# A change to a kernel

A Trainium2 kernel in raw Bass. Each change is traced through the code before it is run; then its result is given, and at the end why.

## The inputs

From the reference program:

~~~python
kernel_name = 'mk_prb_d1_jaxref_r4_7ad9c8'
~~~

The reference program's inputs, by name, type and shape:

~~~text
L0_attn_x: float32 [4, 1024, 256]
L0_attn_qkv_w: float32 [256, 768]
L0_attn_qkv_b: float32 [768]
L0_attn_rq_w: float32 [256, 64]
L0_attn_rq_b: float32 [64]
L0_attn_rkv_w: float32 [256, 128]
L0_attn_rkv_b: float32 [128]
L0_attn_rout_w: float32 [64, 256]
L0_attn_rout_b: float32 [256]
L0_attn_out_w: float32 [256, 256]
L0_attn_out_b: float32 [256]
L0_attn_gl_w: float32 [16, 1]
L0_attn_gr_w: float32 [16, 1]
L0_ffn_gate_w: float32 [64, 256]
L0_ffn_gate_bias: float32 [64]
L0_ffn_We_gate: float32 [64, 256, 128]
L0_ffn_We_up: float32 [64, 256, 128]
L0_ffn_We_down: float32 [64, 128, 256]
L0_ffn_Ws_gate: float32 [256, 128]
L0_ffn_Ws_up: float32 [256, 128]
L0_ffn_Ws_down: float32 [128, 256]
~~~

## The kernel

This version passes the check below. Parts that the changes do not touch are left out, as marked.

~~~python
from contextlib import ExitStack
import concourse.bass as bass
import concourse.mybir as mybir
from concourse.alu_op_type import AluOpType as ALU
ACT = mybir.ActivationFunctionType
AX_X = mybir.AxisListType.X
F32 = mybir.dt.float32
I32 = mybir.dt.int32
U32 = mybir.dt.uint32
BF16 = mybir.dt.bfloat16
P = 128
B, S, D = 4, 1024, 256
T = B * S
NB = T // P
BPS = S // P
DC = D // P
H, HD = 16, 16
HPC = P // HD
NPAIR = H // 2
LD, LH = 64, 4
LHD = LD // LH
VA = HD + 2
UQ = P // 2
WIN = P + UQ
PV = 4 * VA
NLAT = 64
CH = S // NLAT
LPB = P // CH
PPC = NPAIR // DC
E, F, K = 64, 128, 8
G, TG = 8, 4
EPG = E // G
SCALE = 2.5
TILES = (T * K + E * (P - 1)) // P // 4 * 4 + 4
# ... lines 35 to 41 stand in the diff
HALF = NB // 2
MIX = 5
QT = -(-TILES // P)
RING = 8
WE = 3 * D
# ... lines 47 to 53 stand in the diff
SCATTER_HALVES = 30
FILL = 3e38
EPS = 1e-5
NEG = -1e30
FLOOR = -1e20
TINY = 1e-30
def build(nc, A, out):
    with ExitStack() as ctx:
        def sb(name, shape, dt=F32):
            return ctx.enter_context(nc.sbuf_tensor(name, shape, dt))
        def ps(name, shape):
            return ctx.enter_context(nc.psum_tensor(name, shape, F32))
        def sem(name):
            return ctx.enter_context(nc.semaphore(name))
        x_all = sb("x_all", [P, NB, D])
# ... lines 69 to 87 left out
        ident = sb("ident", [P, P])
# ... lines 89 to 99 left out
        shared_mem = sb("shared_mem", [P, 5 * NB * E])
        table = lambda n: shared_mem[:, n * NB * E:(n + 1) * NB * E].rearrange("p (t e) -> p t e", t=NB)
        ra_t, rb_t, scores_t, sc_t = (table(n) for n in (0, 1, 3, 4))
        assert RING * WE <= 3 * NB * E
        ring_gu = shared_mem[:, 0:RING * 2 * D].rearrange("p (r c n) -> p r c n", r=RING, c=DC)
        ring_d = shared_mem[:, RING * 2 * D:RING * WE].rearrange("p (r n) -> p r n", r=RING)
        rows_in = shared_mem[:, 0:ROWS * K * D].rearrange("p (j k d) -> p j k d", j=ROWS, k=K)
        gbias = sb("gbias", [P, E])
        before = sb("before", [P, P], BF16)
# ... lines 109 to 121 stand in the diff
        total_row = sb("total_row", [1, 1], I32)
        sel_b = sb("sel_b", [P, NB, E], BF16)
# ... lines 124 to 136 stand in the diff
        qz = sb("qz", [P, DC, 2, HPC, UQ])
        kT = sb("kT", [P, DC, 2 * P])
        va = sb("va", [P, 2, H, VA])
        v_mid = sb("v_mid", [P, NPAIR, PV])
        oa = sb("oa", [P, H, VA])
# ... lines 142 to 148 left out
        sm_mem = sb("sm", [P, 8 * D])
        nmax = sb("nmax", [P, 4, 2])
        pr_mem = sb("pr", [P, 8 * D])
# ... lines 152 to 167 left out
        met = sb("met", [1, 4])
        rec = sb("rec", [P, H])
        zl = sb("zl", [P, H])
        z = sb("z", [P, H])
        tz = sb("tz", [P, H])
# ... lines 173 to 184 stand in the diff
        zeros = wt[1][:].rearrange("p a c n -> p (a c n)")
        xn_st = sm_mem[:].rearrange("p (j d) -> p j d", j=XN)
        mixedT = sb("mixedT", [P, DC, P])
        tg = sb("tg", [F, P])
        sg = sb("sg", [F, P])
        hs = sb("hs", [F, P])
        first_row = tg
        hsT = sb("hsT", [F, P])
# ... lines 193 to 196 left out
        psM = ps("psM", [P, 512])
        psO = ps("psO", [P, 512])
# ... lines 199 to 247 left out
        masked = sem("masked")
        probs = sem("probs")
        probs_turned = sem("probs_turned")
# ... lines 251 to 275 left out
        acc_done = sem("acc_done")
        stored = sem("stored")
        blocks_begun = sem("blocks_begun")
        cleared = sem("cleared")
# ... lines 280 to 284 left out
        sel_ready = sem("sel_ready")
# ... lines 286 to 291 left out
        tiles_ready = sem("tiles_ready")
        experts_known = sem("experts_known")
        words_ready = sem("words_ready")
        ranks_kept = sem("ranks_kept")
        scatter_in = [sem(f"scatter_in{j}") for j in range(2)]
# ... lines 297 to 302 stand in the diff
        xs_turned = sem("xs_turned")
        xsT_ready = sem("xsT_ready")
        wt_ready = sem("wt_ready")
        gu_ready = sem("gu_ready")
        silu_ready = sem("silu_ready")
        h_ready = sem("h_ready")
        y_kept = sem("y_kept")
        y_out = [sem(f"y_out{j}") for j in range(YS)]
        idx_ready = sem("idx_ready")
        rows_ready = [sem(f"rows_ready{j}") for j in range(ROWS)]
        rows_landed = sem("rows_landed")
# ... lines 314 to 324 stand in the diff
        col = lambda b, n: b.rearrange("(c p) -> p c", p=n)
        W_ALL = 16 * 20
        block = ctx.enter_context(nc.Block())
        @block.sync
        def _(sp):
            def load_x(n):
                t = slice(n * PER, (n + 1) * PER)
                sp.dma_start(x_all[:, t, :], xt[:, t, :]).then_inc(x_in[n], 16)
            load_x(0)
            sp.dma_start(gate_rows, A["L0_ffn_gate_w"]).then_inc(gate_in, 16)
# ... lines 335 to 337 left out
            with nc.allow_non_contiguous_dma("biases, one value a partition"):
                sp.dma_start(gbias[:], spread(A["L0_ffn_gate_bias"])).then_inc(gate_in, 16)
                for dst, src in (
# ... lines 341 to 358 left out
                    (gr[:], spread(A["L0_attn_gr_w"].rearrange("d a -> (d a)"))),
                ):
                    sp.dma_start(dst, src).then_inc(w_in, 16)
                sp.wait_ge(wrout_cleared, 1)
                sp.dma_start(wrout[LD:LD + 1, 0:D], A["L0_attn_rout_b"].rearrange("(a d) -> a d", a=1)).then_inc(w_in, 16)
            for i in range(NB):
                sp.wait_ge(xn_staged, i + 1)
                sp.dma_start(xn_tiles[i], xn_st[:, i % XN, :]).then_inc(xn_out[i % XN], 16)
            sp.wait_ge(tiles_ready, 1)
            with nc.allow_non_contiguous_dma("a column to a row"):
                for q in range(QT):
                    sp.dma_start(expert_row[0:1, q * P:(q + 1) * P], tile_ei[:, q:q + 1]).then_inc(experts_known, 16)
# ... lines 371 to 377 stand in the diff
            for j in range(2):
                stage_scatter(j, 0, True)
            sp.wait_ge(zeros_ready, 1)
            sp.wait_ge(tails_cleared, 16 * (E // EPD))
# ... lines 382 to 393 stand in the diff
            with sp.Fori(RING + 1, NB // 2) as g:
                for j in range(2):
# ... lines 396 to 427 stand in the diff
            steps = 0
            def after(ins):
                nonlocal steps
                steps += 1
                ins.then_inc(pool_order, 1)
                pool.wait_ge(pool_order, steps)
            def fill(v, value, tests):
                for pattern, base, mult, op in tests:
                    after(nc.gpsimd.affine_select(out=v, in_=v, compare_op=op, fill=value, base=base,
                                                  pattern=pattern, channel_multiplier=mult))
# ... lines 438 to 442 left out
            pool.sem_inc(ident_ready, 1)
            nc.gpsimd.memset(zeros, 0.0).then_inc(zeros_ready, 1)
# ... lines 445 to 448 left out
            pool.sem_inc(chunk_ready, 1)
# ... lines 450 to 455 left out
            after(nc.gpsimd.memset(first_row[0:1, :], 1.0))
            for g in range(G):
                after(nc.gpsimd.memset(small[:, 1, :].rearrange("p (t g) -> p t g", g=G)[:, :, g:g + 1], float(G - 1 - g)))
            after(nc.gpsimd.memset(small[:, 3, :], 0.0))
            after(nc.gpsimd.iota(tile_no_i[:], pattern=[[P, QT]], base=0, channel_multiplier=1))
# ... lines 461 to 466 stand in the diff
            fill(own_head[:], 0.0, [([[-HD, HPC]], 0, 1, ALU.is_ge), ([[HD, HPC]], HD - 1, -1, ALU.is_ge)])
            after(nc.gpsimd.memset(rk_head[:], LHD ** -0.5))
            fill(rk_head[:], 0.0, [([[-LHD, LH]], 0, 1, ALU.is_ge), ([[LHD, LH]], LHD - 1, -1, ALU.is_ge)])
            units = lambda x: x.rearrange("p (u t) -> p u t", u=2)
            second = gate_mul[:, 0:2 * WIN]
            for rows_of, shift in ((masks[:, 1, :], 0), (second, UQ)):
                after(nc.gpsimd.memset(rows_of, 0.0))
                fill(units(rows_of), NEG, [([[0, 2], [1, WIN]], shift, -1, ALU.is_ge), ([[0, 2], [-1, WIN]], P - 1 - shift, 1, ALU.is_ge)])
                fill(units(rows_of)[:, 0, :], NEG, [([[1, WIN]], -1 - shift, 1, ALU.is_ge)])
# ... lines 476 to 491 left out
            nc.gpsimd.tensor_tensor(brkz[:], rk_head[:], brk[:].broadcast_to([P, LH]), ALU.mult).then_inc(consts, 1)
# ... lines 493 to 504 left out
            gate_column(wv[:, :, :, HD].rearrange("p c h -> p (c h)"), pr_mem[:, 0:2 * D], gl, DC * H)
            gate_column(bv[:, :, HD], bv_in, gl, H)
            gate_column(wrout[:, D:D + H], wrout[:, 0:D], gr, H)
            pool.sem_inc(gate_cols, 1)
            with pool.Fori(0, NB // 2) as g:
                for j in range(2):
                    i = g * 2 + j
                    pool.wait_ge(xn_staged, i + 1)
                    pool.wait_ge(consts, 1)
                    nc.gpsimd.tensor_tensor(x_all[:, i, :], x_all[:, i, :], bout[:], ALU.add).then_inc(x_biased, 1)
# ... lines 515 to 531 stand in the diff
                    if not first or turned > 0:
                        pool.wait_ge(probs_turned, pairs + turned)
                        pool.sem_inc(blocks_begun, 1)
                elif not first or multiplied > 0:
                    pool.wait_ge(pv_pair, pairs + multiplied)
                    pool.sem_inc(blocks_begun, 1)
            def scatter(j, g, first=False, last=False):
                i = ROWS * g + j
                if not last:
# ... lines 541 to 547 stand in the diff
                    n = j * K + k
                    at = n * SCATTER_HALVES // (ROWS * K)
                    if at != (n - 1) * SCATTER_HALVES // (ROWS * K):
                        pace(at, g * (SCATTER_HALVES // 2), isinstance(g, int) and g == 0)
# ... lines 552 to 558 stand in the diff
                pool.indirect_dma_start(by_tail, bass.IndirectOffsetOnAxis(ap=tail_idx[:, n:n + 1], axis=0),
                                        tail_zeros, None).then_inc(tails_cleared, 16)
            pool.wait_ge(slots_ready, 1)
            pool.wait_ge(tails_cleared, 16 * (E // EPD))
            stage_indices(0, 0, 0)
            for j in range(ROWS):
                scatter(j, 0, first=j < 3)
            with pool.Fori(1, NB // ROWS - 1) as g:
                for j in range(ROWS):
# ... lines 568 to 627 stand in the diff
            pe.wait_ge(gate_in, 32)
            pe.wait_ge(ident_ready, 1)
            for c in range(DC):
                last = nc.tensor.transpose(psM[:, c * E:(c + 1) * E], gate_rows[:, c * P:(c + 1) * P], ident[0:E, 0:E])
# ... lines 632 to 667 left out
            def sum_chunks(m):
                pe.wait_ge(rkv_kept, m + 1)
                for n in range(2):
                    b, t = divmod(2 * m + n, BPS)
                    at = NLAT - LPB - LPB * t
# ... lines 673 to 685 left out
            pe.wait_ge(sel_ready, 1)
# ... lines 687 to 713 left out
            def project_v(i, nth):
                if nth > 1:
                    pe.wait_ge(acc_done, i - 1)
# ... lines 717 to 731 left out
            def turn_mixed(i, live):
# ... lines 733 to 736 left out
                else:
                    pe.wait_ge(acc_done, i)
# ... lines 739 to 748 left out
            def scores(i, p, nth):
# ... lines 750 to 754 left out
                if p >= 2 or nth:
                    pe.wait_ge(masked, 2 * (n - 1))
# ... lines 757 to 763 left out
            def turn_probs(i, p, nth):
                n = i * NPAIR + p
                pe.wait_ge(probs, 2 * n + 2)
# ... lines 767 to 771 left out
                last.then_inc(probs_turned, 1)
# ... lines 773 to 784 left out
            def latent_scores(i, nth):
# ... lines 786 to 788 left out
                mm(psM[:, 0:LH * NLAT], rqT[:], rkz[:, :, batch(i), :].rearrange("p h b n -> p h (b n)"), start=True, stop=True).then_inc(lat_s, 1)
# ... lines 790 to 801 left out
            def latent_out_turn(i):
                pe.wait_ge(lat_kept, i + 1)
                nc.tensor.transpose(psM[:, 0:P], lat[:], ident[:]).then_inc(lat_oT, 1)
            def latent_project(i):
                pe.wait_ge(latT_ready, i + 1)
                mm(psM[:, D - H:2 * D], latT[:], wrout[:], start=True, stop=True).then_inc(remote_ready, 1)
# ... lines 808 to 839 left out
            def attention(start):
# ... lines 841 to 846 left out
                with pe.Fori(start + 2, start + HALF - 1) as i:
                    body(i, 2)
                body(start + HALF - 1, 2, ahead=False)
                body(start + HALF, 2, live=False)
                out_project(start + HALF - 1)
            def turn_tiles(j, u, turn, first):
                pe.wait_ge(xs_in[j], 16 * (turn + 1))
                if not first:
                    pe.wait_ge(xsT_ready, u - 1)
# ... lines 856 to 862 stand in the diff
                return word % E, word // E
            def gate_up(j, u, first):
                if not first:
                    pe.wait_ge(h_ready, u - 1)
                pe.wait_ge(xsT_ready, u + 1)
                pe.wait_ge(wt_ready, u + 1)
                for a in range(2):
                    for n in range(2):
                        for c in range(DC):
                            last = mm(psS[:, j % 2, (2 * a + n) * P:(2 * a + n + 1) * P], wt[j % 2][:, a, c, n * F:(n + 1) * F],
                                      xsT[:, j % 2, a, c, :], start=(c == 0), stop=(c == DC - 1))
                last.then_inc(gu_ready, 1)
            def down(j, u, experts, first):
                pe.wait_ge(h_ready, u + 1)
                if not first:
                    pe.wait_ge(y_kept, u - 1)
# ... lines 879 to 881 left out
                last.then_inc(pairs_done, 1)
# ... lines 883 to 907 left out
            pe.sem_inc(pairs_done, 1)
# ... lines 909 to 911 left out
        def _(act):
# ... lines 913 to 924 left out
            nc.scalar.copy(gateT[:].rearrange("p c e -> p (c e)"), psM[:, 0:DC * E]).then_inc(gw_ready, 1)
# ... lines 926 to 937 left out
            for m in range(NB // 2):
# ... lines 939 to 941 left out
                nc.scalar.copy(rkv_rows[:, m % 2, :], (psT[:, 1, 0:2 * P], psM[:, 0:2 * P])[m % 2]).then_inc(rkv_kept, 1)
            act.wait_ge(lat_summed, NB // 2)
            nc.scalar.copy(lat_rows, psO[:]).then_inc(lat_rows_kept, 1)
# ... lines 945 to 949 left out
            def shift_k(i, c):
                act.wait_ge(s_ready, NPAIR * (i - 1) + PPC * (c + 1))
# ... lines 952 to 962 left out
            def stage(i, nth):
                if nth:
                    act.wait_ge(sh_ready, i)
                nc.scalar.copy(xTs[:], xT_all[:, bass.ds(i, 1), :, :].rearrange("p a c t -> p (a c) t")).then_inc(xT_staged, 1)
            def shift_v(i, c):
                act.wait_ge(pv_pair, NPAIR * (i - 1) + PPC * (c + 1))
# ... lines 969 to 977 left out
            def keep_oa(i, c, nth):
                act.wait_ge(pv_pair, NPAIR * i + PPC * (c + 1))
                if nth:
                    act.wait_ge(mix_steps, MIX * i)
                for u in range(2):
                    for b in range(2):
                        r = slice(b * UQ, (b + 1) * UQ)
                        src = (psO[:], psT[:, 1, :])[c][r, 0:PPC * PV].rearrange("p (n w) -> p n w", n=PPC)
                        at = (2 * u + b) * VA
                        last = nc.scalar.copy(oa[u * UQ:(u + 1) * UQ, c * HPC + b:(c + 1) * HPC:2, :], src[:, :, at:at + VA])
                last.then_inc(o_kept, 1)
            def keep_remote(i, nth):
# ... lines 990 to 992 left out
                nc.scalar.copy(remote_z[:], psM[:, D - H:2 * D]).then_inc(remote_kept, 1)
# ... lines 994 to 1006 left out
            def exps(i, p, nth):
                n = i * NPAIR + p
                if p >= 4 or nth:
                    act.wait_ge(probs_turned, n - 3)
                for par in range(2):
                    act.wait_ge(masked, 2 * n + par + 1)
                    nc.scalar.activation(pr[:, p % 4, par, :], sm[:, p % 4, par, :], ACT.Exp,
                                         bias=nmax[:, p % 4, par:par + 1], scale=-1.0).then_inc(probs, 1)
            def keep_prT(i, p, nth):
                n = i * NPAIR + p
                act.wait_ge(probs_turned, n + 1)
# ... lines 1018 to 1025 left out
            def keep_lprT(i):
                act.wait_ge(lat_turned, i + 1)
                nc.scalar.copy(lprT[:].rearrange("p a t -> p (a t)"), psM[:, 0:2 * P]).then_inc(lprT_ready, 1)
            def keep_latT(i):
                act.wait_ge(lat_oT, i + 1)
                nc.scalar.copy(latT[:], psM[:, 0:P]).then_inc(latT_ready, 1)
# ... lines 1032 to 1093 left out
            def keep_tiles(j, u, first):
                act.wait_ge(xs_turned, u + 1)
                if not first:
                    act.wait_ge(gu_ready, u - 1)
                nc.scalar.copy(xsT[:, j % 2].rearrange("p a c t -> p (a c t)"), psT[:, j % 2, :]).then_inc(xsT_ready, 1)
            def silu(j, u, first):
                act.wait_ge(gu_ready, u + 1)
                if not first:
# ... lines 1102 to 1104 left out
            def keep_weights(j, u, first):
                if not first:
                    act.wait_ge(gu_ready, u - 1)
                for a in range(2):
                    e = act.value_load(expert_row[0:1, bass.ds(2 * u + a, 1)], min_val=0, max_val=E - 1)
# ... lines 1110 to 1124 stand in the diff
                    step(j, 0, j, False)
                with act.Fori(1, PAIRS // XS - 1) as g:
# ... lines 1127 to 1137 stand in the diff
            attention(HALF)
        @block.vector
        def _(dve):
            v = nc.vector
            def measure(n):
                t = slice(n * PER, (n + 1) * PER)
                dve.wait_ge(x_in[n], 16)
                for i in range(n * PER, (n + 1) * PER):
                    v.bn_stats(stats[:, i, :], x_all[:, i, :]).then_inc(stats_done, 1)
                dve.wait_ge(stats_done, (n + 1) * PER)
                v.tensor_tensor(mean[:, t], stats[:, t, 1], stats[:, t, 4], ALU.add).then_inc(mv_done, 1)
                v.tensor_tensor(mdif[:, t], stats[:, t, 1], stats[:, t, 4], ALU.subtract).then_inc(mv_done, 1)
                v.tensor_tensor(var[:, t], stats[:, t, 2], stats[:, t, 5], ALU.add).then_inc(mv_done, 1)
                dve.wait_ge(mv_done, 7 * n + 3)
                v.tensor_scalar(mean[:, t], mean[:, t], 0.5, None, ALU.mult).then_inc(mv_done, 1)
                v.tensor_tensor(mdif[:, t], mdif[:, t], mdif[:, t], ALU.mult).then_inc(mv_done, 1)
                v.tensor_scalar(var[:, t], var[:, t], 1.0 / D, None, ALU.mult).then_inc(mv_done, 1)
                dve.wait_ge(mv_done, 7 * n + 6)
                v.scalar_tensor_tensor(var[:, t], mdif[:, t], 0.25, var[:, t], ALU.mult, ALU.add).then_inc(mv_done, 1)
            def normalise(n):
# ... lines 1158 to 1161 left out
                for i in range(n * PER, (n + 1) * PER):
# ... lines 1163 to 1165 left out
                    v.tensor_scalar(xn_st[:, i % XN, :], x_all[:, i, :], mean[:, i:i + 1], rstd[:, i:i + 1],
                                    ALU.subtract, ALU.mult).then_inc(xn_staged, 1)
            def keep_biased(n):
                dve.wait_ge(score_ready, n + 1)
                t = slice(n * PER, (n + 1) * PER)
                v.tensor_tensor(sc_t[:, t, :], scores_t[:, t, :], gbias[:].unsqueeze(1).broadcast_to([P, PER, E]),
                                ALU.add).then_inc(scores_kept, 1)
# ... lines 1173 to 1225 left out
            for d in range(1, G):
                tt(lost[:, :, d:G], lost[:, :, d:G], beats(d)[:, :, 0:G - d], ALU.add).then_inc(group_steps, 1)
                tt(won[:, :, 0:G - d], won[:, :, 0:G - d], beats(d)[:, :, 0:G - d], ALU.add).then_inc(group_steps, 1)
# ... lines 1229 to 1238 left out
            for par in range(2):
                r = slice(par * NLAT, (par + 1) * NLAT)
                tt(rv[r, :, par::2, 0:LHD],
                   psO[r, :].rearrange("p (b w h d) -> p b w h d", b=B, w=2, h=LH)[:, :, 1, par::2, :],
                   bcast(brv[r, :].rearrange("p (h d) -> p h d", h=LH)[:, par::2, :], B, 1), ALU.add).then_inc(rk_kept, 1)
# ... lines 1244 to 1246 left out
            tt(sel_b[:], ra_t, rb_t, ALU.not_equal).then_inc(sel_ready, 1)
# ... lines 1248 to 1250 left out
            n_e, base, e_a, e_b, e_c, e_d = (per_e[:, n, :] for n in range(6))
# ... lines 1252 to 1262 left out
            ts(base, base, float(P), 1.0, ALU.mult, ALU.add).then_inc(bases_ready, 1)
# ... lines 1264 to 1290 left out
            def stage_mask(i, blk, nth):
# ... lines 1292 to 1294 left out
                if nth:
                    dve.wait_ge(masked, 2 * NPAIR * i)
                v.tensor_copy(mask, masks[:, bass.ds(which, 1), :].rearrange("p a t -> p (a t)")).then_inc(masks_staged, 1)
# ... lines 1298 to 1301 left out
            def mix_sums(i):
                dve.wait_ge(o_kept, DC * (i + 1))
                at = mix_step(v.tensor_scalar(den1[:], oa[:, :, VA - 1], TINY, None, ALU.max), i, 1)
                dve.wait_ge(mix_steps, at)
                at = mix_step(v.reciprocal(rec[:], den1[:]), i, 2)
                dve.wait_ge(mix_steps, at)
                mix_step(v.tensor_tensor(zl[:], oa[:, :, HD], rec[:], ALU.mult), i, 3)
                at = mix_step(v.tensor_tensor(local, oa[:, :, 0:HD], bcast(rec[:], HD, 2), ALU.mult), i, 4)
                dve.wait_ge(mix_steps, at)
                dve.wait_ge(remote_kept, i + 1)
                v.tensor_tensor(z[:], zl[:], remote_z[:, D:D + H], ALU.add).then_inc(z_ready, 1)
                mix_step(v.tensor_tensor(dif[:], local, remote, ALU.subtract), i, 5)
            def mix(i):
                dve.wait_ge(tz_ready, i + 1)
                dve.wait_ge(mix_steps, i * MIX + 5)
                v.scalar_tensor_tensor(dif[:], bcast(tz[:], HD, 2), 1.0, dif[:], ALU.add, ALU.mult).then_inc(gdif_ready, 1)
                dve.wait_ge(gdif_ready, i + 1)
                v.scalar_tensor_tensor(mixed, dif[:], 0.5, remote, ALU.mult, ALU.add).then_inc(mixed_ready, 1)
            def keep_q(i, c, nth):
                dve.wait_ge(q_staged, DC * i + c + 1)
                if nth:
                    dve.wait_ge(s_ready, NPAIR * (i - 1) + PPC * (c + 1))
                v.tensor_tensor(qz[:, c, :, :, :], bcast(qT[:, c, :].rearrange("p (u t) -> p u t", u=2), HPC, 2),
                                bcast(bcast(own_head[:], UQ, 2), 2, 1), ALU.mult).then_inc(q_kept, 1)
            def keep_v(i, c, nth):
# ... lines 1327 to 1330 left out
                v.tensor_tensor(va[:, 1, heads, 0:HD + 1], psV[:, 0:D + H].rearrange("p (h d) -> p h d", h=H)[:, heads, :],
                                bv[:, heads, :], ALU.add).then_inc(v_kept, 1)
            def keep_rq(i, nth):
                if nth:
                    dve.wait_ge(lat_s, i)
                v.tensor_scalar(rqT[:], psV[:, D + H:D + H + P], brq[:], None, ALU.add).then_inc(rq_kept, 1)
            def latent_max(i, blk):
# ... lines 1338 to 1341 left out
                v.tensor_tensor(lsm, psM[:, 0:LH * NLAT].rearrange("p (h n) -> p h n", h=LH), bcast(lat_wide[:, bass.ds(seen, NLAT)], LH, 1),
                                ALU.add).then_inc(lat_steps, 1)
# ... lines 1344 to 1346 left out
                v.scalar_tensor_tensor(lneg, bcast(lmax[:], NLAT, 2), FLOOR, lsm, ALU.max, ALU.subtract).then_inc(lat_neg, 1)
            def latent_out(i):
# ... lines 1349 to 1354 left out
                v.tensor_tensor(lat[:, 0:LD].rearrange("p (h d) -> p h d", h=LH), lo[:, :, 0:LHD], bcast(lrec[:], LHD, 2),
                                ALU.mult).then_inc(lat_kept, 1)
            def keep_shared(i, nth):
                dve.wait_ge(tg_ready, i + 1)
                v.scalar_tensor_tensor(sg[:], tg[:], 1.0, psQ[:, 0:P], ALU.add, ALU.mult).then_inc(sh_steps, 1)
# ... lines 1360 to 1362 left out
                v.scalar_tensor_tensor(hs[:], sg[:], 0.5, psQ[:, P:2 * P], ALU.mult, ALU.mult).then_inc(hs_ready, 1)
            def accumulate(i):
                dve.wait_ge(out_ready, i + 1)
                v.tensor_tensor(x_all[:, i, :], psV[:, D:2 * D], x_all[:, i, :], ALU.add).then_inc(acc_done, 1)
            def mask_pair(i, p, nth):
                n = i * NPAIR + p
                dve.wait_ge(s_ready, n + 1)
                if p >= 4 or nth:
                    dve.wait_ge(probs, 2 * (n - 3))
                v.memset(met[:, p % 4:p % 4 + 1], 0.0)
                for u in range(2):
                    v.tensor_tensor_reduce(sm[:, p % 4, u, :], psS[:, p % 2, u * WIN:(u + 1) * WIN],
                                           mask[:, u * WIN:(u + 1) * WIN], -1.0, -FLOOR, ALU.add, ALU.min,
                                           nmax[:, p % 4, u:u + 1]).then_inc(masked, 1)
            def body(i, blk, nth, live=True, tail=True, ahead=True, last_tail=True, combining=False, closing=False):
                if live:
                    stage_mask(i, blk, nth)
                for s in range(NPAIR):
                    if live:
                        mask_pair(i, s, nth)
                    if closing and s in (1, 2, 5, 7):
                        n = (1, 2, 5, 7).index(s)
                        if n == 0:
                            dve.wait_ge(acc_done, NB - 1)
# ... lines 1387 to 1411 left out
            def add_row(i, n):
                combine(2 * (i - HALF - 1) + n // K, 2 * ((i + 1) % 2) + n // K, (n % K,))
            def combine(t, j, terms):
                for k in terms:
                    if k == 0:
                        dve.wait_ge(rows_landed, t + 1)
                    else:
                        dve.wait_ge(combine_steps, (K - 1) * t + k)
                    row = rows_in[:, bass.ds(j, 1), k, :].rearrange("p a d -> p (a d)")
                    ins = v.scalar_tensor_tensor(x_all[:, t, :], row, w8[:, t, k:k + 1], x_all[:, t, :], ALU.mult, ALU.add)
# ... lines 1422 to 1431 stand in the diff
                with dve.Fori(start + 2, start + HALF - 1) as i:
                    body(i, i % BPS, 2, combining=combining)
                body(start + HALF - 1, BPS - 1, 2, ahead=False, combining=combining)
                body(start + HALF, None, 2, live=False, closing=combining)
                if combining:
                    dve.wait_ge(combined, NB)
                accumulate(start + HALF - 1)
            def make_h(j, u, first):
                dve.wait_ge(silu_ready, u + 1)
                if not first:
# ... lines 1442 to 1457 stand in the diff
                v.scalar_tensor_tensor(pair_row[:], by_pair[:, :, 1], float(E), by_pair[:, :, 0], ALU.mult, ALU.add).then_inc(words_ready, 1)
                for j in range(XS):
                    step(j, 0, j)
                with dve.Fori(1, NB + 1) as g:
                    for j in range(XS):
                        step(j, g, MANY)
                        slot_weights(g - 1, j % 2, range(2 * j, 2 * j + 2))
# ... lines 1465 to 1471 stand in the diff
            dve.wait_ge(pv_pair, HALF * NPAIR)
            experts()
            then(v.tensor_reduce(wsum[:], w8[:], AX_X, ALU.add))
            then(ts(wsum[:], wsum[:], 1e-20, None, ALU.add))
            then(v.reciprocal(wsum[:], wsum[:]))
            then(ts(wsum[:], wsum[:], SCALE, None, ALU.mult))
            tt(w8[:], w8[:], bcast(wsum[:], K, 2), ALU.mult).then_inc(weights_kept, 1)
            dve.wait_ge(weights_kept, 1)
            attention(HALF, True)
# ... lines 1481 to 1497 left out
~~~

## The check

Each version is built for the chip and then run in the instruction-level simulator with its race detector on. The run must end, and the outputs must be finite and agree with the reference within bounds. A version can fail by a data race, a semaphore race, a deadlock, NaN or inf, wrong values, a read of memory that it has not written, or a refusal by the build. The simulator fills memory that was never written with NaN and refuses most reads of bytes that still belong to an earlier tile.

## Change 1, to the kernel above

~~~diff
--- before.py
+++ after.py
@@ -35,7 +35,9 @@
 SLOTS = TILES * P
 PAIRS = TILES // 2
 PE_ROUND = 8
-XS, YS = 4, 2
+XS, YS = 4, 4
+ROW = 272
+META = K + 1
 NX = 4
 XN = 8
 PER = NB // NX
@@ -47,7 +49,7 @@
 ROWS = 4
 ROUND = 2.0 ** 23
 MANY = 9
-ZROWS = 4
+ZROWS = 2
 TROWS = 8
 TBLK = P // TROWS
 EPD = P // TBLK
@@ -109,13 +111,20 @@
         ones = sb("ones", [P, P], BF16)
         small = sb("small", [P, 4, NB * G])
         top8 = sb("top8", [P, NB, K])
-        slot8 = sb("slot8", [P, NB, K])
+        meta = sb("meta", [P, NB, META])
+        slot8 = meta[:, :, 0:K]
+        row_at = sb("row_at", [P, 1])
+        own_slot = sb("own_slot", [P, 2, 2])
+        nth_slot = sb("nth_slot", [P, K])
+        row_nth = sb("row_nth", [P, 2])
+        row_idx = sb("row_idx", [P, YS, 2], U32)
+        nth_parts = sb("nth_parts", [P, 2, K])
         slot_idx = sb("slot_idx", [P, NB, K], U32)
         w8 = sb("w8", [P, NB, K])
         wsum = sb("wsum", [P, NB])
         rkv_rows = table(2).rearrange("p t e -> p (t e)")[:, 0:4 * P].rearrange("p (j n) -> p j n", j=2)
         lat_rows = table(2).rearrange("p t e -> p (t e)")[:, 4 * P:8 * P]
-        tail_zeros = table(2).rearrange("p t e -> p (t e)")[:, 0:TROWS * D]
+        tail_zeros = shared_mem[:, 3 * NB * E - TROWS * ROW:3 * NB * E]
         tail_at = sb("tail_at", [P, EPD])
         tail_own = sb("tail_own", [P, EPD])
         tail_idx = sb("tail_idx", [P, E // EPD], U32)
@@ -124,13 +133,12 @@
         per_e = sb("per_e", [P, 6, E])
         tile_no_i = sb("tile_no_i", [P, QT], I32)
         tile_no = sb("tile_no", [P, QT])
-        tile_cmp = sb("tile_cmp", [P, QT, E])
         tile_e = sb("tile_e", [P, QT])
         tile_ei = sb("tile_ei", [P, QT], I32)
         expert_row = sb("expert_row", [1, QT * P], I32)
         pair_row = sb("pair_row", [1, QT * P // 2], I32)
         ends_row = sb("ends_row", [1, E], I32)
-        x_out_st = sb("x_out_st", [P, 2, D])
+        x_out_st = sb("x_out_st", [P, 2, ROW])
         idx_st = sb("idx_st", [P, ROWS, K], U32)
         xTs = sb("xTs", [P, DC, P])
         qT = sb("qT", [P, DC, P])
@@ -173,12 +181,17 @@
         dif = sb("dif", [P, H, HD])
         gate_rows = dif[0:E].rearrange("p h d -> p (h d)")
         rc_t = sm_mem[:].rearrange("p (t e) -> p t e", e=E)
+        tile_cmp = sm_mem[:, 0:QT * E].rearrange("p (q e) -> p q e", e=E)
         wv_in = pr_mem[:, 0:2 * D].rearrange("p (c n) -> p c n", c=DC)
         bv_in = pr_mem[:, 2 * D:3 * D]
         gate_mul = pr_mem[:, 3 * D:5 * D]
-        xs = pr_mem[:, 0:XS * 2 * D].rearrange("p (j a d) -> p j a d", j=XS, a=2)
-        ys = sm_mem[:, 0:YS * 2 * D].rearrange("p (j a d) -> p j a d", j=YS, a=2)
-        xsT = sm_mem[:, YS * 2 * D:(YS + 2) * 2 * D].rearrange("p (j a c t) -> p j a c t", j=2, a=2, c=DC)
+        more_mem = qz[:].rearrange("p c u h t -> p (c u h t)")
+        xs = [m.rearrange("p (a d) -> p a d", a=2) for m in
+              [pr_mem[:, n * 2 * ROW:(n + 1) * 2 * ROW] for n in range(XS - 1)] + [more_mem[:, 0:2 * ROW]]]
+        ys = [m.rearrange("p (a d) -> p a d", a=2) for m in
+              [sm_mem[:, n * 2 * D:(n + 1) * 2 * D] for n in range(2)] +
+              [more_mem[:, 2 * ROW + n * 2 * D:2 * ROW + (n + 1) * 2 * D] for n in range(2)]]
+        xsT = sm_mem[:, 4 * D:8 * D].rearrange("p (j a c t) -> p j a c t", j=2, a=2, c=DC)
         sgT, hT = (prT_mem[:, n * 4 * P:(n + 1) * 4 * P].rearrange("p (j a t) -> p j a t", j=2, a=2)
                    for n in range(2))
         wt = [sb(f"wt{n}", [P, 2, DC, 2 * F]) for n in range(2)]
@@ -297,6 +310,8 @@
         scattered = [sem(f"scattered{j}") for j in range(2)]
         first_weights = sem("first_weights")
         weights_in = [sem(f"weights_in{j}") for j in range(2)]
+        row_meta = sem("row_meta")
+        row_steps = sem("row_steps")
         experts_ready = sem("experts_ready")
         pairs_done = sem("pairs_done")
         xs_in = [sem(f"xs_in{j}") for j in range(XS)]
@@ -314,11 +329,11 @@
         weights_kept = sem("weights_kept")
         combine_steps = sem("combine_steps")
         combined = sem("combined")
-        slot_rows = nc.dram_tensor("slot_rows", (SLOTS + E * P, D), F32, kind="Internal").ap()
-        slot_outs = nc.dram_tensor("slot_outs", (SLOTS, D), F32, kind="Internal").ap()
+        slot_rows = nc.dram_tensor("slot_rows", (SLOTS + E * P, ROW), F32, kind="Internal").ap()
+        home_rows = nc.dram_tensor("home_rows", (T * K + P, D), F32, kind="Internal").ap()
         xn_tiles = nc.dram_tensor("xn_tiles", (NB, P, D), F32, kind="Internal").ap()
         slot_pairs = slot_rows[0:SLOTS, :].rearrange("(u a p) d -> u p a d", a=2, p=P)
-        out_pairs = slot_outs.rearrange("(u a p) d -> u p a d", a=2, p=P)
+        home = home_rows[0:T * K, :].rearrange("(t p k) d -> t p k d", p=P, k=K)
         xt = A["L0_attn_x"].rearrange("b (t p) d -> p (b t) d", p=P)
         yt = out.rearrange("b (t p) d -> p (b t) d", p=P)
         rows = lambda w: w.rearrange("(c p) n -> p c n", p=P)
@@ -371,7 +386,10 @@
             def stage_scatter(j, i, first):
                 if not first:
                     sp.wait_ge(scattered[j], 16 * K * i)
-                sp.dma_start(x_out_st[:, j, :], xn_tiles[2 * i + j]).then_inc(scatter_in[j], 16)
+                sp.dma_start(x_out_st[:, j, 0:D], xn_tiles[2 * i + j]).then_inc(scatter_in[j], 16)
+                at = meta[:, bass.ds(2 * i + j, 1), :].rearrange("p a n -> p (a n)")
+                with nc.allow_non_contiguous_dma("9 words a row"):
+                    sp.dma_start(x_out_st[:, j, D:D + META], at).then_inc(scatter_in[j], 16)
             sp.wait_ge(slots_ready, 1)
             for j in range(XN):
                 sp.wait_ge(xn_out[j], 16 * (NB // XN))
@@ -382,12 +400,12 @@
             total = sp.value_load(total_row[0:1, 0:1], min_val=T * K // P, max_val=TILES)
             def clear_unused(n):
                 rows_of = slot_rows[bass.ds(total * P + n * (P * ZROWS), P * ZROWS), :]
-                sp.dma_start(rows_of.rearrange("(p r) d -> p (r d)", r=ZROWS), zeros).then_inc(cleared, 16)
+                sp.dma_start(rows_of.rearrange("(p r) d -> p (r d)", r=ZROWS), zeros[:, 0:ZROWS * ROW]).then_inc(cleared, 16)
             for e in range(RING):
                 for j in range(2):
                     stage_scatter(j, e + 1, False)
-                for n in range(2):
-                    clear_unused(2 * e + n)
+                for n in range(E // ZROWS // RING):
+                    clear_unused(E // ZROWS // RING * e + n)
                 sp.dma_start(ring_gu[:, e, :, 0:F], rows(A["L0_ffn_We_gate"][e])).then_inc(first_weights, 16)
                 sp.dma_start(ring_gu[:, e, :, F:2 * F], rows(A["L0_ffn_We_up"][e])).then_inc(first_weights, 16)
                 sp.dma_start(ring_d[:, e, :], A["L0_ffn_We_down"][e]).then_inc(first_weights, 16)
@@ -396,32 +414,50 @@
                     stage_scatter(j, g, False)
             for j in range(2):
                 sp.wait_ge(scattered[j], 16 * K * NB // 2)
-            sp.wait_ge(cleared, 16 * (E // ZROWS))
-            sp.wait_ge(probs_turned, HALF * NPAIR)
-            sp.wait_ge(masked, 2 * HALF * NPAIR)
-            sp.wait_ge(probs, 2 * HALF * NPAIR)
-            def load_pair(j, g, first):
-                u = g * XS + j
-                if not first:
-                    sp.wait_ge(xs_turned, u - XS + 1)
-                sp.dma_start(xs[:, j, :, :], slot_pairs[u]).then_inc(xs_in[j], 16)
-            def store_pair(j, u):
-                sp.wait_ge(y_kept, u + 1)
-                sp.dma_start(out_pairs[u], ys[:, j % YS, :, :]).then_inc(y_out[j % YS], 16)
-            for j in range(XS):
-                load_pair(j, 0, True)
-            with sp.Fori(1, PAIRS // XS) as g:
-                for j in range(XS):
-                    load_pair(j, g, False)
-                    store_pair(j, (g - 1) * XS + j)
-            for j in range(XS):
-                store_pair(j, PAIRS - XS + j)
+            sp.wait_ge(first_weights, 48 * RING)
+            sp.sem_inc(experts_ready, RING)
+            def load_expert(j, e):
+                end = sp.value_load(ends_row[0:1, bass.ds(e - RING, 1)], min_val=1, max_val=PAIRS + 1)
+                sp.wait_ge(pairs_done, end)
+                r = e % RING
+                sp.dma_start(ring_gu[:, r, :, 0:F], rows(A["L0_ffn_We_gate"][e])).then_inc(weights_in[j], 16)
+                sp.dma_start(ring_gu[:, r, :, F:2 * F], rows(A["L0_ffn_We_up"][e])).then_inc(weights_in[j], 16)
+                sp.dma_start(ring_d[:, r, :], A["L0_ffn_We_down"][e]).then_inc(weights_in[j], 16)
+            def announce(j, g):
+                sp.wait_ge(weights_in[j], 48 * (g + 1))
+                sp.sem_inc(experts_ready, 1)
+            for j in range(2):
+                load_expert(j, RING + j)
+            with sp.Fori(1, (E - RING) // 2) as g:
+                for j in range(2):
+                    announce(j, g - 1)
+                    load_expert(j, RING + 2 * g + j)
+            for j in range(2):
+                announce(j, (E - RING) // 2 - 1)
+            sp.wait_ge(pairs_done, PAIRS + 1)
             for j in range(YS):
-                sp.wait_ge(y_out[j], 16 * (PAIRS // YS))
-            with sp.Fori(0, NB) as i:
-                sp.wait_ge(combined, i + 1)
-                sp.wait_ge(acc_done, i + 1)
-                sp.dma_start(yt[:, i, :], x_all[:, i, :]).then_inc(stored, 16)
+                sp.wait_ge(y_out[j], 32 * (PAIRS // YS))
+            def load_rows(j, t):
+                sp.dma_start(rows_in[:, j, :, :], home[t]).then_inc(rows_ready[j], 16)
+            def announce_rows(j, g):
+                sp.wait_ge(rows_ready[j], 16 * (g + 1))
+                sp.sem_inc(rows_landed, 1)
+            def store_block(t):
+                sp.wait_ge(combined, t + 1)
+                sp.wait_ge(acc_done, t + 1)
+                sp.dma_start(yt[:, t, :], x_all[:, t, :]).then_inc(stored, 16)
+            for j in range(ROWS):
+                load_rows(j, j)
+            for j in range(ROWS):
+                announce_rows(j, 0)
+            with sp.Fori(1, NB // ROWS) as g:
+                for j in range(ROWS):
+                    sp.wait_ge(combined, (g - 1) * ROWS + j + 1)
+                    load_rows(j, g * ROWS + j)
+                    store_block((g - 1) * ROWS + j)
+                    announce_rows(j, g)
+            for j in range(ROWS):
+                store_block(NB - ROWS + j)
             sp.wait_ge(stored, 16 * NB)
         @block.gpsimd
         def _(pool):
@@ -461,6 +497,15 @@
             after(nc.gpsimd.tensor_copy(tile_no[:], tile_no_i[:]))
             after(nc.gpsimd.iota(slot_idx[:, 0, :].bitcast(I32), pattern=[[-TBLK, EPD]], base=-TBLK, channel_multiplier=1))
             after(nc.gpsimd.tensor_copy(tail_at[:], slot_idx[:, 0, :].bitcast(I32)))
+            words = slot_idx[:].rearrange("p t k -> p (t k)")[:, 0:NB].bitcast(I32)
+            after(nc.gpsimd.iota(words, pattern=[[K * P, NB]], base=-K * T - P, channel_multiplier=K))
+            after(nc.gpsimd.tensor_copy(meta[:, :, K], words))
+            after(nc.gpsimd.iota(words[:, 0:K], pattern=[[1, K]], base=0, channel_multiplier=0))
+            after(nc.gpsimd.tensor_copy(nth_slot[:], words[:, 0:K]))
+            after(nc.gpsimd.tensor_scalar(row_at[:], tile_no[:, 0:1], float(P), None, ALU.subtract))
+            for a in range(2):
+                after(nc.gpsimd.tensor_scalar(own_slot[:, 0, a:a + 1], tile_no[:, 0:1], float(a * P + 1), None, ALU.add))
+            after(nc.gpsimd.memset(x_out_st[:], 0.0))
             after(nc.gpsimd.memset(tail_own[:], 1.0))
             fill(tail_own[:], 0.0, [([[-TBLK, EPD]], 0, 1, ALU.is_ge), ([[TBLK, EPD]], TBLK - 1, -1, ALU.is_ge)])
             after(nc.gpsimd.memset(own_head[:], HD ** -0.5))
@@ -515,17 +560,6 @@
             def stage_indices(j, t, n):
                 pool.sem_inc(blocks_begun, 1)
                 nc.gpsimd.tensor_copy(idx_st[:, j, :], slot_idx[:, t, :]).then_inc(idx_ready, 1)
-            def load_expert(j, e):
-                end = pool.value_load(ends_row[0:1, bass.ds(e - RING, 1)], min_val=1, max_val=PAIRS + 1)
-                pool.wait_ge(pairs_done, end)
-                pool.sem_inc(blocks_begun, 1)
-                r = e % RING
-                pool.dma_start(ring_gu[:, r, :, 0:F], rows(A["L0_ffn_We_gate"][e])).then_inc(weights_in[j], 16)
-                pool.dma_start(ring_gu[:, r, :, F:2 * F], rows(A["L0_ffn_We_up"][e])).then_inc(weights_in[j], 16)
-                pool.dma_start(ring_d[:, r, :], A["L0_ffn_We_down"][e]).then_inc(weights_in[j], 16)
-            def announce(j, g):
-                pool.wait_ge(weights_in[j], 48 * (g + 1))
-                pool.sem_inc(experts_ready, 1)
             def pace(half, pairs, first):
                 turned, multiplied = half // 2, half // 2 - 1
                 if half % 2 == 0:
@@ -541,7 +575,7 @@
                     if not first:
                         pool.wait_ge(scattered[(j + 1) % 2], 16 * K * ((ROWS // 2) * g + (j - 3) // 2 + 1))
                     stage_indices((j + 1) % ROWS, i + 1, i + 1)
-                pool.wait_ge(scatter_in[j % 2], 16 * ((ROWS // 2) * g + j // 2 + 1))
+                pool.wait_ge(scatter_in[j % 2], 32 * ((ROWS // 2) * g + j // 2 + 1))
                 pool.wait_ge(idx_ready, i + 1)
                 pool.sem_inc(blocks_begun, 1)
                 for k in range(K):
@@ -552,7 +586,9 @@
                     pool.indirect_dma_start(slot_rows, bass.IndirectOffsetOnAxis(ap=idx_st[:, j, k:k + 1], axis=0),
                                             x_out_st[:, j % 2, :], None).then_inc(scattered[j % 2], 16)
             pool.wait_ge(lat_kv, 1)
-            after(nc.gpsimd.memset(tail_zeros, 0.0))
+            after(nc.gpsimd.memset(tail_zeros[:, TROWS * ROW - NB * E:], 0.0))
+            pool.wait_ge(sel_ready, 1)
+            after(nc.gpsimd.memset(tail_zeros[:, 0:TROWS * ROW - NB * E], 0.0))
             pool.wait_ge(tails_known, 1)
             by_tail = slot_rows.rearrange("(n r) d -> n (r d)", r=TROWS)
             for n in range(E // EPD):
@@ -568,60 +604,15 @@
                     scatter(j, g)
             for j in range(ROWS):
                 scatter(j, NB // ROWS - 1, last=j == ROWS - 1)
-            pool.wait_ge(first_weights, 48 * RING)
-            pool.sem_inc(experts_ready, RING)
-            for j in range(2):
-                load_expert(j, RING + j)
-            with pool.Fori(1, (E - RING) // 2) as g:
-                for j in range(2):
-                    announce(j, g - 1)
-                    load_expert(j, RING + 2 * g + j)
-            for j in range(2):
-                announce(j, (E - RING) // 2 - 1)
-            def announce_rows(j, g):
-                pool.wait_ge(rows_ready[j], 16 * K * (g + 1))
-                pool.sem_inc(rows_landed, 1)
-            def gather(j, g, first=False, last=False):
-                i = ROWS * g + j
-                if not last:
-                    if not first:
-                        pool.wait_ge(rows_ready[(j + 1) % ROWS], 16 * K * (g + (j + 1) // ROWS))
-                    stage_indices((j + 1) % ROWS, i + 1, NB + i + 1)
-                if isinstance(g, int) and g == 0:
-                    pool.wait_ge(idx_ready, NB + i + 1)
-                    pool.sem_inc(blocks_begun, 1)
-                else:
-                    pool.wait_ge(combined, i - ROWS + 1)
-                    pool.sem_inc(blocks_begun, 1)
-                    pool.wait_ge(idx_ready, NB + i + 1)
-                    pool.sem_inc(blocks_begun, 1)
-                for k in range(K):
-                    n = j * K + k
-                    if isinstance(g, int) and g == 0:
-                        at = n * 3 // 4
-                        if at != (n - 1) * 3 // 4:
-                            pace(at, HALF * NPAIR, at == 0)
-                    else:
-                        pace(n - 2 * 5, g * (ROWS * 4) + HALF * NPAIR, False)
-                    pool.indirect_dma_start(rows_in[:, j, k, :], None, slot_outs,
-                                            bass.IndirectOffsetOnAxis(ap=idx_st[:, j, k:k + 1], axis=0)
-                                            ).then_inc(rows_ready[j], 16)
-                if not (isinstance(g, int) and i == 0):
-                    announce_rows((j - 1) % ROWS, g + (j - 1) // ROWS)
-            for j in range(2):
-                pool.wait_ge(scattered[j], 16 * K * (NB // 2))
-            for j in range(YS):
-                pool.wait_ge(y_out[j], 16 * (PAIRS // YS))
-            pool.wait_ge(weights_kept, 1)
-            stage_indices(0, 0, NB)
-            for j in range(ROWS):
-                gather(j, 0, first=j < ROWS - 1)
-            with pool.Fori(1, NB // ROWS - 1) as g:
-                for j in range(ROWS):
-                    gather(j, g)
-            for j in range(ROWS):
-                gather(j, NB // ROWS - 1, last=j == ROWS - 1)
-            announce_rows(ROWS - 1, NB // ROWS - 1)
+            def send_home(j, u):
+                pool.wait_ge(y_kept, u + 1)
+                pool.sem_inc(blocks_begun, 1)
+                for a in range(2):
+                    pool.indirect_dma_start(home_rows, bass.IndirectOffsetOnAxis(ap=row_idx[:, j, a:a + 1], axis=0),
+                                            ys[j][:, a, :], None).then_inc(y_out[j], 16)
+            with pool.Fori(0, PAIRS // YS) as g:
+                for j in range(YS):
+                    send_home(j, g * YS + j)
         @block.tensor
         def _(pe):
             mm = nc.tensor.matmul
@@ -856,7 +847,7 @@
                 for a in range(2):
                     for c in range(DC):
                         last = nc.tensor.transpose(psT[:, j % 2, (a * DC + c) * P:(a * DC + c + 1) * P],
-                                                   xs[:, j, a, c * P:(c + 1) * P], ident[:])
+                                                   xs[j][:, a, c * P:(c + 1) * P], ident[:])
                 last.then_inc(xs_turned, 1)
             def experts_of(u):
                 word = pe.value_load(pair_row[0:1, bass.ds(u, 1)], min_val=0, max_val=E * E - 1)
@@ -1110,15 +1101,22 @@
                     act.wait_ge(experts_ready, e + 1)
                     last = nc.scalar.copy(wt[j % 2][:, a, :, :], ring_gu[:, e % RING, :, :])
                 last.then_inc(wt_ready, 1)
-            def step(j, g, nth, final):
+            def load_pair(j, u):
+                act.dma_start(xs[j], slot_pairs[u]).then_inc(xs_in[j], 16)
+            def step(j, g, nth, final, ahead=True):
                 u = g * XS + j
                 if not final:
                     keep_weights((j + 1) % XS, u + 1, nth == 0)
                 silu(j, u, nth < 2)
                 if not final:
                     keep_tiles((j + 1) % XS, u + 1, nth == 0)
+                if ahead and nth > 0:
+                    act.wait_ge(row_meta, u)
+                    load_pair((j + XS - 1) % XS, u + XS - 1)
             def experts():
                 act.wait_ge(experts_known, 16 * QT)
+                for j in range(XS):
+                    load_pair(j, j)
                 keep_weights(0, 0, True)
                 keep_tiles(0, 0, True)
                 for j in range(XS):
@@ -1127,11 +1125,13 @@
                     for j in range(XS):
                         step(j, g, MANY, False)
                 for j in range(XS):
-                    step(j, PAIRS // XS - 1, MANY, j == XS - 1)
+                    step(j, PAIRS // XS - 1, MANY, j == XS - 1, ahead=j < 1)
             attention(0)
             act.wait_ge(masked, 2 * HALF * NPAIR)
             act.wait_ge(pv_pair, HALF * NPAIR)
             act.wait_ge(cleared, 16 * (E // ZROWS))
+            for j in range(2):
+                act.wait_ge(scattered[j], 16 * K * (NB // 2))
             experts()
             act.wait_ge(xs_turned, PAIRS)
             act.wait_ge(pairs_done, PAIRS + 1)
@@ -1422,10 +1422,11 @@
                     ins.then_inc(combine_steps if k < K - 1 else combined, 1)
             def attention(start, combining):
                 nth = min(start, 2)
+                if combining:
+                    for j in range(YS):
+                        dve.wait_ge(y_out[j], 32 * (PAIRS // YS))
                 keep_q(start, 0, nth)
                 if combining:
-                    for j in range(YS):
-                        dve.wait_ge(y_out[j], 16 * (PAIRS // YS))
                     dve.wait_ge(gu_ready, PAIRS)
                 body(start, 0, nth, tail=False)
                 body(start + 1, 1, max(nth, 1), last_tail=False, combining=combining)
@@ -1442,16 +1443,32 @@
                     dve.wait_ge(pairs_done, u)
                 v.tensor_tensor(hT[:, j % 2, :, :], psS[:, j % 2, :].rearrange("p (a n) -> p a n", a=2)[:, :, P:2 * P],
                                 sgT[:, j % 2, :, :], ALU.mult).then_inc(h_ready, 1)
-            def keep_y(j, u, turn, first):
+            def keep_y(j, u, turn):
                 dve.wait_ge(pairs_done, u + 2)
-                if not first:
-                    dve.wait_ge(y_out[j % YS], 16 * turn)
-                v.tensor_copy(ys[:, j % YS, :, :].rearrange("p a d -> p (a d)"), (psM, psO)[j % 2][:]).then_inc(y_kept, 1)
+                if not (isinstance(turn, int) and turn == 0):
+                    dve.wait_ge(y_out[j], 32 * turn)
+                v.tensor_copy(ys[j].rearrange("p a d -> p (a d)"), (psM, psO)[j % 2][:]).then_inc(y_kept, 1)
+            def keep_meta(j, u, turn):
+                if not (isinstance(u, int) and u == 0):
+                    dve.wait_ge(row_meta, u)
+                    dve.wait_ge(row_steps, 2 * u)
+                if not (isinstance(turn, int) and turn == 0):
+                    dve.wait_ge(y_out[j], 32 * turn)
+                for a in range(2):
+                    last = v.scalar_tensor_tensor(nth_parts[:, a, :], xs[j][:, a, D:D + K], own_slot[:, j % 2, a:a + 1], nth_slot[:],
+                                                  ALU.is_equal, ALU.mult, accum_out=row_nth[:, a:a + 1])
+                last.then_inc(row_steps, 1)
+                v.tensor_scalar(own_slot[:, (j + 1) % 2, :], own_slot[:, j % 2, :], 2.0 * P, None, ALU.add)
+                dve.wait_ge(row_steps, 2 * u + 1)
+                v.tensor_tensor(nth_parts[:, :, 0], xs[j][:, :, D + K], row_nth[:], ALU.add).then_inc(row_steps, 1)
+                dve.wait_ge(row_steps, 2 * u + 2)
+                v.tensor_scalar(row_idx[:, j, :], nth_parts[:, :, 0], row_at[:], float(K * T + P), ALU.min, ALU.add).then_inc(row_meta, 1)
             def step(j, g, nth):
                 u = g * XS + j
                 make_h(j, u, nth < 2)
+                keep_meta(j, u, g)
                 if nth > 0:
-                    keep_y((j - 1) % XS, u - 1, 2 * g + (j + 1) // YS - 1, nth <= 2)
+                    keep_y((j - 1) % XS, u - 1, g if j > 0 else g - 1)
             def experts():
                 dve.wait_ge(experts_known, 16 * QT)
                 by_pair = expert_row[:].rearrange("p (u a) -> p u a", a=2)
@@ -1465,7 +1482,7 @@
                 with dve.Fori(NB + 1, PAIRS // XS) as g:
                     for j in range(XS):
                         step(j, g, MANY)
-                keep_y(XS - 1, PAIRS - 1, PAIRS // YS - 1, False)
+                keep_y(XS - 1, PAIRS - 1, PAIRS // YS - 1)
             dve.wait_ge(x_biased, NB)
             attention(0, False)
             dve.wait_ge(probs, 2 * HALF * NPAIR)
~~~

### Trace

1. Hunks in order.
 - Constants: YS=4, ROW=272, META=9, ZROWS=2.
 - Buffers: `meta` holds `slot8` plus a column K. New `row_at`, `own_slot`, `nth_slot`, `row_nth`, `row_idx`, `nth_parts`. `tail_zeros` moves, and `tile_cmp` becomes part of `sm_mem`. `x_out_st` widens. `xs`, `ys` use `pr_mem`, `sm_mem` and `qz`.
 - Semaphores `row_meta`, `row_steps`. DRAM: wider `slot_rows`, new `home_rows`.
 - sync: metadata joins the staging, clears are resized, and it takes the expert weights, home-row loads and stores.
 - gpsimd: new constants, split tail memset, `send_home` replaces loads and gathers.
 - tensor: `xs[j]`. scalar: issues `load_pair`. vector: `keep_meta`, new `y_out` counts.

2. Sizes. T=4096 and NB=32, so TILES = 40896//128//4*4+4 = 320, SLOTS=40960, PAIRS=160. `qz` has 2·2·8·64 = 2048 words a partition. xs[3] takes 0..543 and ys[2], ys[3] take 544..1567. `pr_mem` has 2048 words and three xs take 1632. `sm_mem` holds ys[0], ys[1] in 0..1023 and xsT in 1024..2047. No overlap. The dropped 768-byte `tile_cmp` more than offsets the small growth.

3. Clears. `zeros` has 1024 words and 2·272=544 are used. The loop issues 8 rounds of 4, which is 32 DMAs of 256 rows, or 8192 rows. At least 256 tiles are used, so rows through tile 320 are covered. The scalar wait is `16 * (E // ZROWS)` = 512, which equals 32·16.

4. Does `tail_zeros` tread on live data? It is words 3968..6143. Words 4096 on were zeroed after `lat_kv`, as before. Words 3968..4095 belong to `rb_t`, and are zeroed after `sel_ready`, which the instruction reading `ra_t, rb_t` raises. Any later use of `rb_t` lies in lines left out. Weight loads over the area follow sync's `tails_cleared` wait.

5. `tile_cmp` is `sm_mem[:, 0:192]`, shared with `rc_t` and `xn_st`. The lines that write and read `tile_cmp` and `rc_t` there are left out; the verdict does not rest on them.

6. Metadata values. Column K is 1024t + 8p − 32768 − 128. `tile_no[:,0]` is p, so `own_slot` starts at p+128a+1, and each pair adds 256. The printed `base` step ends with `+ 1.0`, which fits a slot stored plus one. For a filled row, the equality-times-`nth_slot` sum is k. The sum column K + k is at most −129, below `row_at` = p−128, so min keeps it. Adding 32896 gives 8(128t+p)+k, the row `home` reads. All values are exact in fp32.

7. What does an empty row give? Slots are at least 1, so zero matches nothing and the sum is 0. The min yields p−128, and the index is 32768+p, within `T * K + P`. Indices are unique inside one DMA. Two DMAs, a=0 and a=1 of an empty pair, both write row 32768+p with no wait between them. The DMA queues do not order them. These rows are outside `home_rows[0:T * K, :]` and nothing reads them, so values are unaffected. A detector resolving indirect addresses could still report this write pair; the passing scatter already has unordered indirect writes to one tensor, though to distinct rows. This remains open as a risk.

8. Staging. Each trip adds 32 to `scatter_in[j]`, and the wait is 32·(trip+1). The next staging waits `scattered[j]`, so no later increments can fill the count. Padding words 265..271 come from the `x_out_st` memset. It precedes the `tail_own` constants on gpsimd, whose users feed the tail and slot work; the exact wait is left out.

9. Load of xs. Trip 0 issues pairs 0..3. Step 1 waits `row_meta` 1 and loads pair 4 into xs[0]. `keep_tiles` for pair 2 had waited `xs_turned` 3, so PE has read pair 0, and `row_meta` 1 covers the vector read. Middle step u=50 loads 53 into xs[1], last held by 49. Last trip: `ahead=j < 1` loads pair 159 at u=156 and nothing after. Vector sees the data through `silu_ready`, `gu_ready`, `xsT_ready`, `xs_turned`, `xs_in[j]`.

10. Were waits lost when loads left sync? Removed were `cleared`, `probs_turned`, `masked`, `probs`. Scalar waits `masked` 2·HALF·NPAIR, so all scores have read `qz`; `pv_pair` follows the turned probabilities, so `pr_mem` is free. It also waits `cleared` and both `scattered`, which cover the DRAM source.

11. `keep_meta` chain. At u: wait `row_meta` u and `row_steps` 2u. The two reductions raise 2u+1, waited. The sum raises 2u+2, waited before the index instruction. The unsignalled `own_slot` update sits between signalled instructions of the strict FIFO vector queue, and the next trip waits 2u+2. The next trip rewrites `nth_parts` and `row_nth` only after `row_meta`. Operands are SBUF from partition 0.

12. `y_out`. Each pair adds 32. At g=1, j=0, `keep_meta` waits 32 on slot 0: pair 0, kept in step 1 and sent. `keep_y` for pair 3 then waits 32·(g−1)=0. For g=5, j=2, pair 21 in slot 1 waits 160, five earlier pairs. Last: pair 159 waits 32·39. The final wait is 32·40=1280 on every slot. No cycle: `send_home` needs only `y_kept`. Its `row_idx` was written ahead of that copy; for pairs before the last a `row_meta` wait also stands between, and for 159 the queue order does.

13. Weights on sync. Loads of experts 8 and 9 wait for ring entries of 0 and 1, and the announcement of 8 precedes the load of 10, as on gpsimd. Sync no longer feeds xs, so in its own queue no load of xs stands behind its waits for `pairs_done`.

14. Home rows. Sync waits `pairs_done` 161 and all `y_out`, which follow vector's last keep, hence its `slot_weights` reads of the tables under `rows_in`. `load_rows(j, 4)` waits `combined` 1. Combining block 31 needs the store of 27, i.e. `acc_done` 28, reached before body 32. The `rows_ready` target 16·(g+1) matches one DMA a trip.

15. Second attention. `keep_q` overwrites ys[2], ys[3] and xs[3] in `qz`; the `y_out` waits now stand before it. `mask_pair` over `sm_mem` follows the same waits.

16. Weighing. No certain fault appears. The riskiest new access is xs[3] and two ys inside `qz`, closed by scalar's `masked` wait going in and the moved `y_out` wait coming out. The shared dump rows and the unseen `rb_t` and `sm_mem` uses hold the remaining doubt. The forecast is a pass.

Verdict before the run: it passes the check (chance of passing: 66 in 100).

### Result

The version failed with a data race.

~~~text
RaceCondition: Single-core race (core 0)
WRITE(home_rows) without proper synchronization with prior op WRITE(home_rows) that updates y_out1 to 48, but this WRITE only waited on y_out1 >= 32. Both are SDMA packets (numbered per (queue, engine) ring, over the whole run, in the order their producers registered them): prior is packet #274 on SWDGE queue 0 (qPoolDynamic) engine 0; current is packet #279 on SWDGE queue 0 (qPoolDynamic) engine 0: same ring (engine 0), but no packet from #274 up to (not including) #279 carries DMB or WB, and a bit on the later packet itself orders nothing before it. Remedy: DMB or WB on the earlier packet (o [cut]
Prior Instruction I-1692 :  PL DMACopy out=[dt.float32@home_rows_set:[[256, 32896], [1, 256]]] in=[dt.float32@sm_set+512:[[2048, 128], [1, 256]], dt.uint32@row_idx_set+2:[[8, 128], [1, 1]], R[Pool_last_index_1690]] queue=qPoolDynamic mode=Copy oob_is_err=True cce_op=AluOpType.bypass single_packet=False ant_dge_precooked=False  update:S[y_out1]+=16
Current Instruction I-1715 :  PL DMACopy out=[dt.float32@home_rows_set:[[256, 32896], [1, 256]]] in=[dt.float32@qz_set+1312:[[2048, 128], [1, 256]], dt.uint32@row_idx_set+7:[[8, 128], [1, 1]], R[Pool_last_index_1713]] queue=qPoolDynamic mode=Copy oob_is_err=True cce_op=AluOpType.bypass single_packet=False ant_dge_precooked=False  update:S[y_out3]+=16
~~~

## Trying a fix

Step 7 found it: shared dump rows. The prior write is pair 5, a=0 (`y_out1` to 48); the current one, `qz_set+1312` and `row_idx_set+7`, is `ys[3]`, a=1, likely pair 7. The remedy text is cut. Every slot needs its own dump row, which also keeps sends overlapping.

~~~diff
--- before.py
+++ after.py
@@ -114,5 +114,4 @@
         meta = sb("meta", [P, NB, META])
         slot8 = meta[:, :, 0:K]
-        row_at = sb("row_at", [P, 1])
         own_slot = sb("own_slot", [P, 2, 2])
         nth_slot = sb("nth_slot", [P, K])
@@ -331,8 +330,8 @@
         combined = sem("combined")
         slot_rows = nc.dram_tensor("slot_rows", (SLOTS + E * P, ROW), F32, kind="Internal").ap()
-        home_rows = nc.dram_tensor("home_rows", (T * K + P, D), F32, kind="Internal").ap()
+        home_rows = nc.dram_tensor("home_rows", (SLOTS + 1 + T * K, D), F32, kind="Internal").ap()
         xn_tiles = nc.dram_tensor("xn_tiles", (NB, P, D), F32, kind="Internal").ap()
         slot_pairs = slot_rows[0:SLOTS, :].rearrange("(u a p) d -> u p a d", a=2, p=P)
-        home = home_rows[0:T * K, :].rearrange("(t p k) d -> t p k d", p=P, k=K)
+        home = home_rows[SLOTS + 1:SLOTS + 1 + T * K, :].rearrange("(t p k) d -> t p k d", p=P, k=K)
         xt = A["L0_attn_x"].rearrange("b (t p) d -> p (b t) d", p=P)
         yt = out.rearrange("b (t p) d -> p (b t) d", p=P)
@@ -499,9 +498,8 @@
             after(nc.gpsimd.tensor_copy(tail_at[:], slot_idx[:, 0, :].bitcast(I32)))
             words = slot_idx[:].rearrange("p t k -> p (t k)")[:, 0:NB].bitcast(I32)
-            after(nc.gpsimd.iota(words, pattern=[[K * P, NB]], base=-K * T - P, channel_multiplier=K))
+            after(nc.gpsimd.iota(words, pattern=[[K * P, NB]], base=SLOTS + 1, channel_multiplier=K))
             after(nc.gpsimd.tensor_copy(meta[:, :, K], words))
             after(nc.gpsimd.iota(words[:, 0:K], pattern=[[1, K]], base=0, channel_multiplier=0))
             after(nc.gpsimd.tensor_copy(nth_slot[:], words[:, 0:K]))
-            after(nc.gpsimd.tensor_scalar(row_at[:], tile_no[:, 0:1], float(P), None, ALU.subtract))
             for a in range(2):
                 after(nc.gpsimd.tensor_scalar(own_slot[:, 0, a:a + 1], tile_no[:, 0:1], float(a * P + 1), None, ALU.add))
@@ -1463,5 +1461,5 @@
                 v.tensor_tensor(nth_parts[:, :, 0], xs[j][:, :, D + K], row_nth[:], ALU.add).then_inc(row_steps, 1)
                 dve.wait_ge(row_steps, 2 * u + 2)
-                v.tensor_scalar(row_idx[:, j, :], nth_parts[:, :, 0], row_at[:], float(K * T + P), ALU.min, ALU.add).then_inc(row_meta, 1)
+                v.tensor_tensor(row_idx[:, j, :], nth_parts[:, :, 0], own_slot[:, j % 2, :], ALU.max).then_inc(row_meta, 1)
             def step(j, g, nth):
                 u = g * XS + j
~~~

An empty row sums to 0, so `ALU.max` yields slot plus one, 1 to 40960, unique over all sends. A filled row yields 40961 to 73728, exact in fp32 and inside `home_rows`. `own_slot[:, j % 2, :]` is next rewritten after the `row_meta` wait. Risks are the larger DRAM tensor, the integer output of `tensor_tensor`, and a later fault in the second attention or the home-row loads that this race hid. A pass is likelier than not. Chance of passing: 77 in 100.

The patched version passed the check.

The run confirms that separate spare rows end the reported race; the patched version was not run on a chip. The patch cures the fault for the check and keeps the sends overlapping. It gives up DRAM: `home_rows` grows from 32896 to 73729 rows. "Every slot needs its own dump row" asks too much: only sends that no wait orders need different rows.

## Why change 1 failed

The rule that decides is the message's own, and the Trainium skill's page on DMA agrees: sharing an engine and queue does not order two writes, while a wait for completion does. Here an empty lane p of any tile is sent to row 32768 + p, and the later send had waited only for `y_out1 >= 32`, not for the 48 of the earlier one. Before the change, `store_pair` wrote each pair to its own `out_pairs[u]`, so no two stores met.

No chip harm follows from the collision (not run): `home` in the failing version reads only `home_rows[0:T * K, :]`, so the contested rows are never read.

On a chip. Only the checker objects to this; by the code and the pages no harm to the result on a chip follows (not run).

The trace in hindsight. Step 7 found that no wait stands between writes of the same spare row, then left it as "a risk". Step 16 counted it as doubt and forecast a pass. The check fails on two accesses to the same DRAM memory, at least one of them a write, that nothing orders; it makes no exception for rows nobody reads. The comparison with the scatter did not help, since step 7 itself said those rows are distinct.

Step 7 also drew the collision too narrowly, as the two halves of an empty pair. Every partly filled tile sends its gaps to the same rows, and `send_home` for different j has no wait on another slot's `y_out`. The printed `row_at[:]`, identical for every j and a, showed this.

Step 12 closed `row_idx` for pair 159 by its queue order ahead of the copy that raises the waited `y_kept`. The patched version keeps that order, so it is not this failure.

To carry over. When indirect scatters send unused lanes to spare rows, check that each DMA that can be in flight at once has its own spare rows, and that reuse waits for completion; that the rows are never read saves the values but not this check.
